# Stage-1 layer normalisation moved from the Vector engine to GpSimd, ahead of the output-bias add

A Trainium2 kernel in raw Bass, reviewed for correctness before it was run.

## The reference

~~~python
import numpy as np
import jax
import jax.numpy as jnp
def _softmax(x, axis=-1):
    return jax.nn.softmax(x, axis=axis)
def _gelu(x):
    return jax.nn.gelu(x, approximate=True)
def _silu(x):
    return jax.nn.silu(x)
def _sigmoid(x):
    return jax.nn.sigmoid(x)
def _layernorm(x, axis=-1, eps=1e-05):
    m = jnp.mean(x, axis=axis, keepdims=True)
    v = jnp.var(x, axis=axis, keepdims=True)
    return (x - m) / jnp.sqrt(v + eps)
def _scatter_add(tgt, idx, src, axis=0):
    return tgt.at[idx].add(src)
def _segment_sum(src, seg, n):
    return jax.ops.segment_sum(src, seg, n)
kernel_name = 'mk_xattn_ffn_d1_seqx_r8_43a415'
def setup_inputs(seed: int=0):
    np.random.seed(seed)
    _w = jnp.asarray
    def _rec_inputs():
        import jax
        import jax.numpy as jnp
        _rk = jax.random.key(seed)
        x = -0.0002928 + 1 * jax.random.normal(jax.random.fold_in(_rk, 1), (128, 64, 128), jnp.float32)
        _lenS = 64 - jax.random.randint(jax.random.fold_in(_rk, 7), (128,), 0, max(1, 64 // 4) + 1, jnp.int32)
        _lenS2 = 64 - jax.random.randint(jax.random.fold_in(_rk, 8), (128,), 0, max(1, 64 // 4) + 1, jnp.int32)
        _ctx_1024P = jax.random.normal(jax.random.fold_in(_rk, 11), (128, 16, 128), jnp.float32)
        _ctx_1024c = jax.random.dirichlet(jax.random.fold_in(_rk, 511), 0.3 * jnp.ones((16,), jnp.float32), (128, 64))
        _ctx_1024t = jnp.einsum('bsk,bkd->bsd', _ctx_1024c, _ctx_1024P)
        _ctx_1024t = _ctx_1024t * jax.lax.rsqrt(jnp.mean(jnp.square(_ctx_1024t)) + 1e-12) * 0.953939
        ctx_1024 = -1.39393e-06 + 0.999914 * (_ctx_1024t + 0.3 * jax.random.normal(jax.random.fold_in(_rk, 611), (128, 64, 128), jnp.float32))
        return (x, ctx_1024)
    x, ctx_1024 = _rec_inputs()
    def _L0_xattn_setup():
        import jax, jax.numpy as jnp
        import numpy as np
        D_MODEL = 128
        NUM_HEADS = 16
        D_K = D_MODEL // NUM_HEADS
        def _split_heads(x, B, S):
            return x.reshape(B, S, NUM_HEADS, D_K).transpose(0, 2, 1, 3)
        key = jax.random.key(seed)
        ks = jax.random.split(key, 12)
        B, S, D = (2, 256, D_MODEL)
        s = 1.0 / np.sqrt(D)
        inp = {'Q': jax.random.normal(ks[0], (B, S, D), jnp.float32), 'K': jax.random.normal(ks[1], (B, S, D), jnp.float32), 'V': jax.random.normal(ks[2], (B, S, D), jnp.float32), 'Wq': jax.random.normal(ks[3], (D, D), jnp.float32) * s, 'bq': jax.random.normal(ks[4], (D,), jnp.float32) * s, 'Wk': jax.random.normal(ks[5], (D, D), jnp.float32) * s, 'bk': jax.random.normal(ks[6], (D,), jnp.float32) * s, 'Wv': jax.random.normal(ks[7], (D, D), jnp.float32) * s, 'bv': jax.random.normal(ks[8], (D,), jnp.float32) * s, 'Wo': jax.random.normal(ks[9], (D, D), jnp.float32) * s, 'bo': jax.random.normal(ks[10], (D,), jnp.float32) * s}
        return inp
    _L0_xattn_all = _L0_xattn_setup()
    _L0_xattn_in = {k: v for k, v in _L0_xattn_all.items() if k in ('Wq', 'bq', 'Wk', 'bk', 'Wv', 'bv', 'Wo', 'bo')}
    del _L0_xattn_all
    def _L0_ffn_setup():
        import jax, jax.numpy as jnp
        import numpy as np
        D_MODEL, D_FF, N_EXP = (128, 512, 8)
        key = jax.random.key(seed)
        ks = jax.random.split(key, 8)
        s = lambda fan_in: 1.0 / np.sqrt(fan_in)
        x = jax.random.normal(ks[0], (4, 256, D_MODEL), dtype=jnp.float32)
        Wr = jax.random.uniform(ks[1], (N_EXP, D_MODEL), jnp.float32, -s(D_MODEL), s(D_MODEL))
        br = jax.random.uniform(ks[2], (N_EXP,), jnp.float32, -s(D_MODEL), s(D_MODEL))
        W1 = jax.random.uniform(ks[3], (N_EXP, D_FF, D_MODEL), jnp.float32, -s(D_MODEL), s(D_MODEL))
        b1 = jax.random.uniform(ks[4], (N_EXP, D_FF), jnp.float32, -s(D_MODEL), s(D_MODEL))
        W2 = jax.random.uniform(ks[5], (N_EXP, D_MODEL, D_FF), jnp.float32, -s(D_FF), s(D_FF))
        b2 = jax.random.uniform(ks[6], (N_EXP, D_MODEL), jnp.float32, -s(D_FF), s(D_FF))
        return {'x': x, 'Wr': Wr, 'br': br, 'W1': W1, 'b1': b1, 'W2': W2, 'b2': b2}
    _L0_ffn_all = _L0_ffn_setup()
    _L0_ffn_in = {k: v for k, v in _L0_ffn_all.items() if k in ('Wr', 'br', 'W1', 'b1', 'W2', 'b2')}
    del _L0_ffn_all
    return {'x': x, 'ctx_1024': ctx_1024, 'L0_xattn_Wq': _L0_xattn_in['Wq'], 'L0_xattn_bq': _L0_xattn_in['bq'], 'L0_xattn_Wk': _L0_xattn_in['Wk'], 'L0_xattn_bk': _L0_xattn_in['bk'], 'L0_xattn_Wv': _L0_xattn_in['Wv'], 'L0_xattn_bv': _L0_xattn_in['bv'], 'L0_xattn_Wo': _L0_xattn_in['Wo'], 'L0_xattn_bo': _L0_xattn_in['bo'], 'L0_ffn_Wr': _L0_ffn_in['Wr'], 'L0_ffn_br': _L0_ffn_in['br'], 'L0_ffn_W1': _L0_ffn_in['W1'], 'L0_ffn_b1': _L0_ffn_in['b1'], 'L0_ffn_W2': _L0_ffn_in['W2'], 'L0_ffn_b2': _L0_ffn_in['b2']}
def reference(x, ctx_1024, L0_xattn_Wq, L0_xattn_bq, L0_xattn_Wk, L0_xattn_bk, L0_xattn_Wv, L0_xattn_bv, L0_xattn_Wo, L0_xattn_bo, L0_ffn_Wr, L0_ffn_br, L0_ffn_W1, L0_ffn_b1, L0_ffn_W2, L0_ffn_b2):
    import jax
    import jax.numpy as jnp
    def _L0_xattn_ref(Q, K, V, Wq, bq, Wk, bk, Wv, bv, Wo, bo):
        import jax, jax.numpy as jnp
        import numpy as np
        D_MODEL = 128
        NUM_HEADS = 16
        D_K = D_MODEL // NUM_HEADS
        def _split_heads(x, B, S):
            return x.reshape(B, S, NUM_HEADS, D_K).transpose(0, 2, 1, 3)
        B, S, D = Q.shape
        q = _split_heads(Q @ Wq.T + bq, B, S)
        k = _split_heads(K @ Wk.T + bk, B, S)
        v = _split_heads(V @ Wv.T + bv, B, S)
        scale = 1.0 / np.sqrt(D_K).astype(np.float32)
        scores = jnp.einsum('bhqd,bhkd->bhqk', q, k) * scale
        probs = jax.nn.softmax(scores, axis=-1)
        out = jnp.einsum('bhqk,bhkd->bhqd', probs, v)
        out = out.transpose(0, 2, 1, 3).reshape(B, S, D)
        return out @ Wo.T + bo
    def _L0_ffn_ref(x, Wr, br, W1, b1, W2, b2):
        import jax, jax.numpy as jnp
        import numpy as np
        D_MODEL, D_FF, N_EXP = (128, 512, 8)
        B, S, D = x.shape
        xf = x.reshape(-1, D)
        logits = xf @ Wr.T + br
        expert_idx = jnp.argmax(logits, axis=-1)
        h = jax.nn.relu(jnp.einsum('td,efd->etf', xf, W1) + b1[:, None, :])
        y = jnp.einsum('etf,edf->etd', h, W2) + b2[:, None, :]
        out = y[expert_idx, jnp.arange(xf.shape[0])]
        return out.reshape(B, S, D)
    x = x + _L0_xattn_ref(_layernorm(x, axis=-1), ctx_1024, ctx_1024, L0_xattn_Wq, L0_xattn_bq, L0_xattn_Wk, L0_xattn_bk, L0_xattn_Wv, L0_xattn_bv, L0_xattn_Wo, L0_xattn_bo)
    x = x + _L0_ffn_ref(_layernorm(x, axis=-1), L0_ffn_Wr, L0_ffn_br, L0_ffn_W1, L0_ffn_b1, L0_ffn_W2, L0_ffn_b2)
    return x
_drawn_inputs = setup_inputs
def setup_inputs(seed=0):
    import zlib
    import numpy as np
    out = dict(_drawn_inputs(seed))
    spreads = {}
    factors = {'L0_xattn_bk': 8.0, 'L0_ffn_b1': 3.258}
    for name, (base, spread) in spreads.items():
        noise = np.random.default_rng([zlib.crc32(name.encode()), seed]).standard_normal(out[name].shape)
        drawn = base * np.exp(spread * noise) if base else spread * noise
        out[name] = jnp.asarray(drawn.astype(out[name].dtype))
    for name, factor in factors.items():
        out[name] = (out[name] * factor).astype(out[name].dtype)
    return out
~~~

## The kernel before

This version passed the check below.

Parts that the change does not touch are left out, as marked.

~~~python
import concourse.bass as bass
from concourse import mybir
from contextlib import ExitStack
import numpy as np
P = 128
D = 128
SEQ = 64
BATCH = 128
TOK = BATCH * SEQ
NT = TOK // P
GT = 4
NG = NT // GT
GW = GT * P
H = 16
DK = D // H
HP = H // 2
E = 8
F = 512
FC = F // P
CAP = TOK + P
NB = TOK // P + E - 1
PADS = NB - TOK // P
ROWS = E * CAP + PADS * P
ST = 8
NS = NT // ST
RR = 8
ID, MU, RS = D, D + 1, D + 2
RW = D + 4
WEW = F + FC + D
EPS = 1e-5
SCALE = float(1.0 / np.sqrt(np.float32(DK)))
C_ID, C_TRI, C_ONE, C_OWN, C_DEN, C_SEL, C_PREF, C_BASE, C_LIM, C_BLK, C_EPS, C_1H, C_END = np.cumsum(
    [0, P, P, P, 2 * DK, GT * 64, GT * P, E, E, NT, NB, 1, ST]).tolist()
(W_Q, W_K, W_V, W_BQ, W_BK, W_O, W_BV, W_BO, W_R, W_BR, W_END) = np.cumsum(
    [0, D, D, D, 1, 1, D, P, D, E, E]).tolist()
def constants():
# ... lines 37 to 41 left out
    for r in range(2):
        half = slice(SEQ * r, SEQ * r + SEQ)
        c[half, C_OWN + DK * r:C_OWN + DK * (r + 1)] = 1
        for t in range(GT):
            for z in range(2):
                c[half, C_DEN + 64 * t + 32 * z + 16 * z + DK * r + t:C_DEN + 64 * t + 32 * z + 16 * z + DK * (r + 1):GT] = 1
    for t in range(GT):
        c[:, C_SEL + P * t:C_SEL + P * (t + 1)] = (p[:, None] // DK == p[None, :] // DK) & (p[:, None] % DK == t)
    c[:, C_PREF:C_PREF + E] = E - np.arange(E)
# ... lines 51 to 57 left out
    ids = np.ascontiguousarray(np.arange(TOK, dtype=np.int32).reshape(NT, P).T)
    return c, pad, ids
L_RD = 6
L_MUL = 7
L_X1 = 8
M_BN = L_X1 + 1
M_MOM = M_BN + ST - 1
M_SEED = 17
M_INV = (18, 19)
M_TR = L_X1 + 2
M_LG = M_TR + 1
M_TOP = 20
M_HOT = 21
M_RANK = 21
M_POS = 22
M_OUT = 22
INV_STEPS = 12
RK = 2 * P + 2 * ST * E
STEPS = NT - ST + M_OUT + ST // 2
class Step:
# ... lines 78 to 80 left out
    def back(self, k):
        q, r = divmod(self.r - k, self.ring)
        return Step(self.it + q if q else self.it, r, self.ring)
    def turn(self, k):
        return self.it * (self.ring // k) + self.r // k + 1
    def batch(self, m):
        if self.r != m % ST:
            return None
        j = self.it - m // ST if m >= ST else self.it
        return None if isinstance(j, int) and not 0 <= j < NS else j
def need(eng, sem, value):
    if not isinstance(value, int) or value > 0:
        eng.wait_ge(sem, value)
def steps(eng, first, last, ring, body, peel=0, tail=0):
    lo = -(-max(first, peel) // ring)
    hi = (last - tail) // ring
# ... lines 97 to 105 left out
        body(Step(n // ring, n % ring, ring))
def each_step(body):
    for n in range(STEPS):
        body(Step(n // ST, n % ST, ST))
def build(nc, x, ctxT, wts, we, w2, con, pad, ids, out):
    f32, i32 = mybir.dt.float32, mybir.dt.int32
    ALU, ACT, AX = mybir.AluOpType, mybir.ActivationFunctionType, mybir.AxisListType
    x_v = x.rearrange("(t p) d -> p t d", p=P)
    rows = nc.dram_tensor("rows", (ROWS, RW), f32).ap()
    ctx = ExitStack()
    with ctx:
        def sb(name, *shape, dt=f32):
            return ctx.enter_context(nc.sbuf_tensor(name, list(shape), dt))
        def sem(name):
            return ctx.enter_context(nc.semaphore(name))
        def sems(name, n):
            return [sem(f"{name}{i}") for i in range(n)]
        X = sb("X", P, NT, RW)
        BIG = sb("BIG", P, 3 * TOK)
        QT = BIG[:, 0:TOK]
        KT = BIG[:, TOK:2 * TOK]
        V = BIG[:, 2 * TOK:3 * TOK]
        C = sb("C", P, C_END)
        ident = C[:, C_ID:C_ID + P]
        W = sb("W", P, W_END)
        WQ, WK, WV, WO, BV = (W[:, a:a + D] for a in (W_Q, W_K, W_V, W_O, W_BV))
        BO = W[:, W_BO:W_BO + D]
        BQK = W[:, W_BQ:W_BQ + 2]
        WR, BR = W[:, W_R:W_R + E], W[:, W_BR:W_BR + E]
        X1T = sb("X1T", P, 4, 2, P)
        STAT2, MS2 = sb("STAT2", P, ST, 6), sb("MS2", P, 4, ST)
        VAR2 = sb("VAR2", P, ST)
        HALF, Y, YY = sb("HALF", P, ST), sb("Y", P, ST), sb("YY", P, ST)
        LG, PREF = sb("LG", P, ST, E), sb("PREF", P, ST, E)
        TOP = sb("TOP", P, ST)
        HOT = sb("HOT", P, ST + 1, E, dt=mybir.dt.bfloat16)
        COUNT = sb("COUNT", P, 2, P, dt=mybir.dt.bfloat16)
        BASE = sb("BASE", P, E)
        POS = sb("POS", P, ST + 1, E)
        DEST = sb("DEST", P, ST)
        STAT, MS = sb("STAT", P, GT, 6), sb("MS", P, 4, GT)
        MV = sb("MV", P, 2, 2, GT)
        SD, RSTD = sb("SD", P, 2, GT), sb("RSTD", P, GT)
        KM = sb("KM", P, 2, HP, GW)
        SB = sb("SB", P, 2, H * SEQ)
        MX = sb("MX", P, 2, H)
        PT = sb("PT", P, 2, HP, P)
        XN = SB[:].rearrange("p r (t d) -> p (r t) d", d=D)[:, 0:2 * GT, :].rearrange("p (r t) d -> p r t d", r=2)
        XNT = SB[:, 1, :].rearrange("p (r w) -> p r w", r=2)
        CT = PT[:].rearrange("p r (k a) d -> p (r k) (a d)", k=2)
        VP = sb("VP", P, 2, 2, HP, 32)
        NUM = sb("NUM", P, 8, P)
        RD = sb("RD", P, 2, P)
        OT = sb("OT", P, 2, P)
        def big(at, *shape):
            n = int(np.prod(shape))
            v = BIG[:, at:at + n]
            if len(shape) == 2:
                v = v.rearrange("p (a b) -> p a b", a=shape[0])
            if len(shape) == 3:
                v = v.rearrange("p (a b c) -> p a b c", a=shape[0], b=shape[1])
            return v, at + n
        at = 0
        PADR, at = big(at, RW)
        CMP, at = big(at, NB * E)
        TE, at = big(at, 6, E)
        TB, at = big(at, 4, NB)
        TABI, at = big(at, 2, NB)
        TABI = TABI[0:1].bitcast(i32)
        WE, at = big(at, E, WEW)
        RT, at = big(at, RR, RW)
        RN, at = big(at, 4, P)
        XT, at = big(at, 2, P)
        km = KM[:].rearrange("p r h k -> p (r h k)")
        W2 = km[:, 0:E * F].rearrange("p (e c d) -> p e c d", e=E, c=FC)
        WS = km[:, E * F:E * F + 4 * WEW].rearrange("p (r f) -> p r f", r=4)
        HT = SB[:, 0, :].rearrange("p (r f) -> p r f", r=2)
        YO = SB[:, 1, :].rearrange("p (r d) -> p r d", r=RR)
        assert at <= 3 * TOK
        IDS = sb("IDS", P, NT, dt=i32)
        DESTI = sb("DESTI", P, ST, dt=i32)
        CNTI = sb("CNTI", 1, E, dt=i32)
        PS = ctx.enter_context(nc.psum_tensor("PS", [P, 8 * 512], f32))
        def bank(k, n=1):
            return PS[:, 512 * k:512 * (k + n)]
        con_in, w_in, ids_in, w2_in = sem("con_in"), sem("w_in"), sem("ids_in"), sem("w2_in")
        x_in, ct_in = sems("x_in", 4), sems("ct_in", 4)
        stat_done, mv_done, sd_done, rstd_done, xn_done = (sem(n) for n in ("stat_done", "mv_done", "sd_done", "rstd_done", "xn_done"))
        xt_done, xnt_ready = sem("xt_done"), sem("xnt_ready")
        q_done, k_done, v_done = sem("q_done"), sem("k_done"), sem("v_done")
        q_kept, k_kept, v_kept = sem("q_kept"), sem("k_kept"), sem("v_kept")
        bo_mm, bo_ready, xb_done = sem("bo_mm"), sem("bo_ready"), sem("xb_done")
        zeroed = sem("zeroed")
        km_in = sems("km_in", 2)
# ... lines 200 to 223 left out
        def _(sp):
            def load_group(s):
                def go(before):
                    if before:
                        sp.wait_ge(stat_done, s.n - 3)
                    sp.dma_start(X[:, bass.ds(s.n * GT, GT), 0:D], x_v[:, bass.ds(s.n * GT, GT), :]).then_inc(x_in[s.r], 16)
                    if isinstance(s.n, int) and s.n == 0:
                        sp.dma_start(C[:], con).then_inc(con_in, 16)
                        sp.dma_start(W[:], wts).then_inc(w_in, 16)
                        sp.dma_start(IDS[:], ids).then_inc(ids_in, 16)
                    if before:
                        sp.wait_ge(v_done, s.n - 3)
                        sp.wait_ge(k_done, s.n - 3)
                    sp.dma_start(CT[:, s.r, :], ctxT[:, bass.ds(s.n * GW, GW)]).then_inc(ct_in[s.r], 16)
                go(not isinstance(s.n, int) or s.n >= 4)
            steps(sp, 0, NG, 4, load_group, peel=4)
            sp.wait_ge(zeroed, 2)
            def spread(s):
                sp.wait_ge(q_kept, s.n + 1)
                sp.sem_inc(spread_go, 1)
                need(sp, s_done, GT * (s.n - 1))
                sp.sem_inc(spread_go, 1)
                at = bass.ds(s.n * GW, GW)
                for g in range(2):
                    for j in range(HP):
                        own = slice(SEQ * g + DK * j, SEQ * g + DK * (j + 1))
                        sp.dma_start(KM[own, s.r, j, :], KT[own, at]).then_inc(km_in[s.r], 16)
            steps(sp, 0, NG, 2, spread, peel=2)
            sp.wait_ge(s_done, NT)
            sp.dma_start(W2, w2).then_inc(w2_in, 16)
            sp.wait_ge(vp_done, NT)
            for r in range(2):
                sp.wait_ge(km_in[r], 16 * H * (NG // 2))
            sp.dma_start(PADR[:], pad).then_inc(padr_in, 16)
            sp.dma_start(WE[:], we).then_inc(we_in, 16)
            sp.wait_ge(padr_in, 16)
            for k in range(PADS):
                sp.dma_start(rows[E * CAP + k * P:E * CAP + (k + 1) * P, :], PADR[:]).then_inc(pads_out, 16)
            sp.wait_ge(cnt_ready, 1)
            for e in range(E):
                end = sp.value_load(CNTI[0:1, e:e + 1], min_val=0, max_val=ROWS - P)
                sp.dma_start(rows[bass.ds(end, P), :], PADR[:]).then_inc(pads_out, 16)
            sp.wait_ge(tab_ready, 1)
            sp.wait_ge(pads_out, 16 * (PADS + E))
            def load_block(s):
                whole = not isinstance(s.n, int)
                if whole or s.n < NB:
                    row = sp.value_load(TABI[0:1, 0, bass.ds(s.n, 1)], min_val=0, max_val=ROWS - P)
                    if isinstance(s.n, int) and s.n == 0:
                        for q in range(4):
                            sp.wait_ge(routed[q], 16 * NT // 4)
                    need(sp, y_out[s.r], 16 * s.it)
                    sp.dma_start(RT[:, s.r, :], rows[bass.ds(row, P), :]).then_inc(rt_in[s.r], 16)
            steps(sp, 0, NB, RR, load_block, peel=RR)
        @block.gpsimd
        def _(pool):
            nc.gpsimd.memset(KM[:], 0.0).then_inc(zeroed, 1)
            nc.gpsimd.memset(VP[:], 0.0).then_inc(zeroed, 1)
            pool.wait_ge(ids_in, 16)
            nc.gpsimd.tensor_copy(X[:, :, ID:ID + 1].bitcast(i32), IDS[:].unsqueeze(2)).then_inc(id_done, 1)
            nc.gpsimd.memset(X[:, :, RS + 1:RW], 0.0).then_inc(id_done, 1)
            pool.wait_ge(bo_ready, 1)
            def add_bias(s):
                pool.wait_ge(xn_done, s.n + 1)
                g = X[:, bass.ds(s.n * GT, GT), 0:D]
                nc.gpsimd.tensor_tensor(g, g, BO.unsqueeze(1).to_broadcast([P, GT, D]), ALU.add).then_inc(xb_done, 1)
            steps(pool, 0, NG, 2, add_bias)
            pool.wait_ge(v_kept, NG)
            pool.wait_ge(zeroed, 2)
            pool.wait_ge(id_done, 2)
            last_row, last_token = pool.to_reg(ROWS - 1), pool.to_reg(TOK - 1)
            def newton(j, first, last):
                for k in range(first, last):
                    turn, part = divmod(k, 4)
                    if part == 0:
                        op = nc.gpsimd.tensor_tensor(YY[:], Y[:], Y[:], ALU.mult)
                    elif part == 1:
                        op = nc.gpsimd.tensor_tensor(YY[:], YY[:], HALF[:], ALU.mult)
                    elif part == 2:
                        op = nc.gpsimd.tensor_tensor(YY[:], C[:, C_1H:C_1H + ST], YY[:], ALU.subtract)
                    else:
                        end = Y[:] if turn < INV_STEPS // 4 - 1 else X[:, bass.ds(j * ST, ST), RS]
                        op = nc.gpsimd.tensor_tensor(end, YY[:], Y[:], ALU.mult)
                    op.then_inc(inv_step, 1)
                    pool.wait_ge(inv_step, INV_STEPS * j + k + 1)
            def masks(s):
                if s.n < NT:
                    t = s
                    need(pool, od_done, t.n - 1)
                    for z in range(2):
                        dst = VP[:, t.r % 2].rearrange("p b (c z) m -> p (b c) z m", z=2)[:, :, z, 16 * z:16 * z + 16].rearrange("p g (r w) -> p g r w", w=DK)
                        v = V[:, bass.ds(t.n * P, P)].rearrange("p (g z w) -> p g z w", z=2, w=DK)[:, :, z, :].unsqueeze(2).to_broadcast([P, 8, 2, DK])
                        own = C[:, C_OWN:C_OWN + 2 * DK].rearrange("p (r w) -> p r w", w=DK).unsqueeze(1).to_broadcast([P, 8, 2, DK])
                        last = nc.gpsimd.tensor_tensor(dst, v, own, ALU.mult)
                    last.then_inc(vp_done, 1)
                j = s.batch(M_OUT)
                if j is not None:
                    pool.wait_ge(dest_done, j + 1)
                    for q in range(4):
                        need(pool, routed[q], 16 * (ST // 4) * j)
                    pool.sem_inc(sent, 1)
                    nc.gpsimd.tensor_copy(DESTI[:], DEST[:]).then_inc(desti_done, 1)
                    pool.wait_ge(desti_done, j + 1)
                    pool.sem_inc(sent, 1)
                j = s.batch(M_INV[0])
                if j is not None:
                    pool.wait_ge(seed_step, 4 * j + 4)
                    newton(j, 0, 6)
                j = s.batch(M_INV[1])
                if j is not None:
                    newton(j, 6, INV_STEPS)
                for t in range(ST):
                    j = s.batch(M_OUT + t // 2)
                    if j is not None:
                        pool.sem_inc(sent, 1)
                        nc.gpsimd.indirect_dma_start(
                            out=rows, out_offset=bass.IndirectOffsetOnAxis(ap=DESTI[:, t:t + 1], axis=0),
                            in_=X[:, j * ST + t, :], in_offset=None,
                            bounds_check=last_row, oob_is_err=False).then_inc(routed[t % 4], 16)
            each_step(masks)
            def home(s):
                pool.wait_ge(yo_ready, s.n + 1)
                pool.sem_inc(sent, 1)
                nc.gpsimd.indirect_dma_start(
                    out=out, out_offset=bass.IndirectOffsetOnAxis(ap=RT[:, s.r, ID:ID + 1].bitcast(i32), axis=0),
                    in_=YO[:, s.r, :], in_offset=None, bounds_check=last_token, oob_is_err=False).then_inc(y_out[s.r], 16)
            steps(pool, 0, NB, RR, home)
            for r in range(RR):
                pool.wait_ge(y_out[r], 16 * len(range(r, NB, RR)))
        @block.scalar
        def _(act):
            act.wait_ge(con_in, 16)
            def root(n, dst, src, slots, mv, sd, rstd):
                need(act, rstd, n + 1 - slots)
                act.wait_ge(mv, n + 1)
                nc.scalar.activation(dst, src, ACT.Sqrt, bias=C[:, C_EPS:C_EPS + 1]).then_inc(sd, 1)
            def keep(t):
                whole = not isinstance(t.n, int)
                if whole or t.n < NG:
                    root(t.n, SD[:, t.r, :], MV[:, t.r, 1, :], 2, mv_done, sd_done, rstd_done)
                if not whole and t.n < 1:
                    return
                s = t.back(1)
                act.wait_ge(xt_done, s.n + 1)
                need(act, q_done, s.n - 1)
                nc.scalar.copy(XNT[:, s.r, :], bank(s.r)).then_inc(xnt_ready, 1)
                if isinstance(s.n, int) and s.n == 0:
                    act.wait_ge(w_in, 16)
                act.wait_ge(k_done, s.n + 1)
                nc.scalar.activation(KT[:, bass.ds(s.n * GW, GW)], bank(4 + s.r), ACT.Identity, bias=BQK[:, 1:2]).then_inc(k_kept, 1)
                act.wait_ge(v_done, s.n + 1)
                nc.scalar.copy(V[:, bass.ds(s.n * GW, GW)], bank(6 + s.r)).then_inc(v_kept, 1)
                act.wait_ge(q_done, s.n + 1)
                nc.scalar.activation(QT[:, bass.ds(s.n * GW, GW)], bank(2 + s.r), ACT.Identity, bias=BQK[:, 0:1]).then_inc(q_kept, 1)
            steps(act, 0, NG + 1, 2, keep, peel=4, tail=1)
            def softmax(s):
                n = s.n
# ... lines 381 to 392 left out
                        nc.scalar.copy(X1T[:, i].rearrange("p t d -> p (t d)"), bank(6)[:, 2 * P:4 * P]).then_inc(x1t_ready, 1)
                if 1 <= n < NT + 1:
                    act.wait_ge(pt_done, 2 * (n - 1) + 2)
                    nc.scalar.copy(PT[:, (n - 1) % 2, 4:8, :].rearrange("p a b -> p (a b)"), bank(4)).then_inc(pt_ready, 1)
                if n < NT:
                    act.wait_ge(sub_done, n + 1)
                    nc.scalar.activation(SB[:, n % 2, :], SB[:, n % 2, :], ACT.Exp, scale=SCALE).then_inc(exp_done, 1)
            each_step(softmax)
            act.wait_ge(we_in, 16)
            act.wait_ge(tab_ready, 1)
            def ffn(s):
                whole = not isinstance(s.n, int)
                if whole or 1 <= s.n < NB + 1:
                    b = s.back(1)
                    act.wait_ge(bx_done, b.n + 1)
                    need(act, h_done, b.n - 1)
                    nc.scalar.copy(XT[:, b.r % 2, :], bank(b.r % 2)[:, 0:P]).then_inc(bxt_ready, 1)
                if whole or s.n < NB:
                    need(act, h_done, s.n - 3)
                    need(act, yx_done, s.n - 3)
                    ex = act.value_load(TABI[0:1, 1, bass.ds(s.n, 1)], min_val=0, max_val=E - 1)
                    nc.scalar.copy(WS[:, s.r % 4, :], WE[:, bass.ds(ex, 1), :].rearrange("p e f -> p (e f)")).then_inc(ws_ready, 1)
                if whole or s.n >= 2:
                    b = s.back(2)
                    act.wait_ge(hb_done, b.n + 1)
                    nc.scalar.activation(HT[:, b.r % 2, :], HT[:, b.r % 2, :], ACT.Relu).then_inc(h_ready, 1)
            steps(act, 0, NB + 2, RR, ffn, peel=RR, tail=2)
        @block.vector
        def _(dve):
            def moments(n, st, ms, mean, var, half, gap, mv, var_read):
                m0, m1, v0, v1 = (st[:, :, k] for k in (1, 4, 2, 5))
                need(dve, mv, n)
                nc.vector.tensor_tensor(ms[:, 0, :], m0, m1, ALU.add)
                nc.vector.tensor_tensor(ms[:, 1, :], v0, v1, ALU.add)
                nc.vector.tensor_tensor(ms[:, 2, :], m0, m1, ALU.subtract).then_inc(half, 1)
                dve.wait_ge(half, n + 1)
                need(dve, *var_read)
                nc.vector.tensor_scalar(mean, ms[:, 0, :], 0.5, None, ALU.mult)
                nc.vector.scalar_tensor_tensor(ms[:, 3, :], ms[:, 2, :], 0.25, ms[:, 2, :], ALU.mult, ALU.mult).then_inc(gap, 1)
                dve.wait_ge(gap, n + 1)
                nc.vector.scalar_tensor_tensor(var, ms[:, 1, :], 1.0 / D, ms[:, 3, :], ALU.mult, ALU.add).then_inc(mv, 1)
            def inverse(n, inv, root, sd, rstd, done):
                need(dve, done, n)
                dve.wait_ge(sd, n + 1)
                nc.vector.reciprocal(inv, root).then_inc(rstd, 1)
                dve.wait_ge(rstd, n + 1)
            def normalise(dst, src, mean, inv):
                return nc.vector.tensor_scalar(dst, src, mean, inv, ALU.subtract, ALU.mult)
            def stage1(s):
                whole = not isinstance(s.n, int)
                if whole or s.n < NG:
                    dve.wait_ge(x_in[s.r], 16 * (s.it + 1))
                    xg = X[:, bass.ds(s.n * GT, GT), 0:D]
                    need(dve, half_done, s.n)
                    for t in range(GT):
                        last = nc.vector.bn_stats(STAT[:, t, :], xg[:, t, :])
                    last.then_inc(stat_done, 1)
                    dve.wait_ge(stat_done, s.n + 1)
                    need(dve, xn_done, s.n - 1)
                    moments(s.n, STAT, MS, MV[:, s.r % 2, 0, :], MV[:, s.r % 2, 1, :], half_done, gap_done, mv_done, (sd_done, s.n - 1))
                if whole or 1 <= s.n < NG + 1:
                    b = s.back(1)
                    need(dve, xt_done, b.n - 1)
                    xb = X[:, bass.ds(b.n * GT, GT), 0:D]
                    inverse(b.n, RSTD[:], SD[:, b.r % 2, :], sd_done, rstd_done, xn_done)
                    for t in range(GT):
                        last = normalise(XN[:, b.r % 2, t, :], xb[:, t, :], MV[:, b.r % 2, 0, t:t + 1], RSTD[:, t:t + 1])
                    last.then_inc(xn_done, 1)
                if not whole and s.n == 1:
                    dve.wait_ge(w_in, 16)
                    dve.wait_ge(bo_mm, 1)
                    nc.vector.tensor_tensor(BO, bank(7)[:, 0:D], BO, ALU.add).then_inc(bo_ready, 1)
                    dve.wait_ge(wr_mm, 1)
                    nc.vector.scalar_tensor_tensor(WR, bank(7)[:, D:D + E], -1.0 / D, WR, ALU.mult, ALU.add).then_inc(wr_ready, 1)
            steps(dve, 0, NG + 1, 4, stage1, peel=4, tail=1)
            nc.vector.memset(HOT[:, ST, :], 0.0).then_inc(zero_row, 1)
            nc.vector.tensor_copy(COUNT[:].rearrange("p a b -> p (a b)"), C[:, C_TRI:C_TRI + 2 * P]).then_inc(zero_row, 1)
            nc.vector.tensor_copy(BASE[:], C[:, C_BASE:C_BASE + E]).then_inc(base_carry, 1)
            def stage3_early(s):
                j = s.batch(M_TOP)
                if j is not None:
                    need(dve, dest_done, j)
                    need(dve, hot_done, j)
                    dve.wait_ge(lgp_done, 4 * j + 4)
                    dve.wait_ge(inv_step, INV_STEPS * (j + 1))
                    nc.vector.tensor_tensor(PREF[:], bank(7)[:, 2 * P + ST * E * (j % 2):2 * P + ST * E * (j % 2 + 1)].rearrange("p (t e) -> p t e", e=E),
                                            X[:, bass.ds(j * ST, ST), RS:RS + 1].to_broadcast([P, ST, E]), ALU.mult).then_inc(scaled, 1)
                    dve.wait_ge(scaled, j + 1)
                    nc.vector.tensor_tensor(LG[:], PREF[:], BR.unsqueeze(1).to_broadcast([P, ST, E]), ALU.add).then_inc(lg_ready, 1)
                    dve.wait_ge(lg_ready, j + 1)
                    nc.vector.tensor_reduce(TOP[:], LG[:], axis=AX.X, op=ALU.max).then_inc(top_done, 1)
                    dve.wait_ge(top_done, j + 1)
                    nc.vector.tensor_tensor(PREF[:], LG[:], TOP[:].unsqueeze(2).to_broadcast([P, ST, E]), ALU.is_ge).then_inc(eq_done, 1)
                j = s.batch(M_HOT)
                if j is not None:
                    dve.wait_ge(eq_done, j + 1)
                    nc.vector.tensor_tensor(LG[:], PREF[:], C[:, C_PREF:C_PREF + E].unsqueeze(1).to_broadcast([P, ST, E]), ALU.mult).then_inc(pref_done, 1)
                    dve.wait_ge(pref_done, j + 1)
                    nc.vector.tensor_reduce(TOP[:], LG[:], axis=AX.X, op=ALU.max).then_inc(best_done, 1)
                    dve.wait_ge(best_done, j + 1)
                    need(dve, rank_done, j)
                    need(dve, posm_done, j)
                    nc.vector.tensor_tensor(HOT[:, 0:ST, :], LG[:], TOP[:].unsqueeze(2).to_broadcast([P, ST, E]), ALU.is_ge).then_inc(hot_done, 1)
                j = s.batch(M_POS)
                if j is not None:
                    dve.wait_ge(rank_done, j + 1)
                    dve.wait_ge(base_carry, j + 1)
                    dve.wait_ge(hot_done, j + 1)
                    need(dve, posm_done, j)
                    nc.vector.tensor_tensor(POS[:], bank(7)[:, RK:RK + (ST + 1) * E].rearrange("p (t e) -> p t e", e=E),
                                            BASE[:].unsqueeze(1).to_broadcast([P, ST + 1, E]), ALU.add).then_inc(pos_done, 1)
                    dve.wait_ge(pos_done, j + 1)
                    nc.vector.tensor_copy(BASE[:], POS[:, ST, :]).then_inc(base_carry, 1)
                    nc.vector.tensor_tensor(LG[:], POS[:, 0:ST, :], HOT[:, 0:ST, :], ALU.mult).then_inc(posm_done, 1)
                    dve.wait_ge(posm_done, j + 1)
                    need(dve, desti_done, j)
                    nc.vector.tensor_reduce(DEST[:], LG[:], axis=AX.X, op=ALU.add).then_inc(dest_done, 1)
            def stage2(s):
                n = s.n
                stage3_early(s)
                sc = bank(2 * (n % 2), 2).rearrange("p (h k) -> p h k", h=H)
                if n < NT:
                    dve.wait_ge(s_done, n + 1)
                    nc.vector.tensor_reduce(MX[:, n % 2, :], sc, axis=AX.X, op=ALU.max).then_inc(mx_done, 1)
                g, late = divmod(n - L_RD, GT)
                if late == 0 and 0 <= g < NG:
                    dve.wait_ge(od_done, GT * g + GT)
                    nc.vector.reciprocal(RD[:, g % 2, :], bank(5)[:, P * (g % 2):P * (g % 2) + P]).then_inc(rd_done, 1)
                if n < NT:
                    dve.wait_ge(mx_done, n + 1)
                    need(dve, pt_done, 2 * (n - 1))
                    nc.vector.tensor_tensor(SB[:, n % 2].rearrange("p (h k) -> p h k", h=H), sc,
                                            MX[:, n % 2, :].unsqueeze(2).to_broadcast([P, H, SEQ]), ALU.subtract).then_inc(sub_done, 1)
                need(dve, rdx_done, min(n - L_MUL + 1, NT))
                need(dve, wo_done, min(n - L_X1 + 1, NT))
# ... lines 528 to 535 left out
                if 0 <= m < NT:
                    dve.wait_ge(num_kept, m + 1)
                    nc.vector.tensor_tensor(OT[:, m % 2, :], bank(7)[:, 0:P], NUM[:, m % 8, :], ALU.mult).then_inc(ot_ready, 1)
                m = n - L_X1
                if 0 <= m < NT:
                    nc.vector.tensor_tensor(X[:, m, 0:D], bank(7)[:, P:2 * P], X[:, m, 0:D], ALU.add).then_inc(x1_done, 1)
                stage3_late(s)
            def stage3_late(s):
                for t in range(ST):
                    j = s.batch(M_BN + t)
                    if j is not None:
                        if isinstance(s.n, int):
                            dve.wait_ge(x1_done, j * ST + t + 1)
                        x1 = X[:, bass.ds(j * ST + t, 1), 0:D].rearrange("p a d -> p (a d)")
                        nc.vector.bn_stats(STAT2[:, t, :], x1).then_inc(stat2, 1)
                j = s.batch(M_MOM)
                if j is not None:
                    dve.wait_ge(stat2, ST * j + ST)
                    moments(j, STAT2, MS2, X[:, bass.ds(j * ST, ST), MU], VAR2[:], half2, gap2, mv2, (inv_step, INV_STEPS * j))
                j = s.batch(M_SEED)
                if j is not None:
                    dve.wait_ge(mv2, j + 1)
                    nc.vector.tensor_scalar(VAR2[:], VAR2[:], EPS, None, ALU.add).then_inc(seed_step, 1)
                    dve.wait_ge(seed_step, 4 * j + 1)
                    nc.vector.tensor_scalar(YY[:].bitcast(i32), VAR2[:].bitcast(i32), 1, None, ALU.logical_shift_right).then_inc(seed_step, 1)
                    dve.wait_ge(seed_step, 4 * j + 2)
                    nc.vector.tensor_scalar(Y[:].bitcast(i32), YY[:].bitcast(i32), -1.0, float(0x5f3759df), ALU.mult, ALU.add).then_inc(seed_step, 1)
                    dve.wait_ge(seed_step, 4 * j + 3)
                    nc.vector.tensor_scalar(HALF[:], VAR2[:], 0.5, None, ALU.mult).then_inc(seed_step, 1)
                    dve.wait_ge(seed_step, 4 * j + 4)
            dve.wait_ge(xb_done, NG)
            each_step(stage2)
            for r in range(2):
                dve.wait_ge(km_in[r], 16 * H * (NG // 2))
            dve.wait_ge(vp_done, NT)
            dve.wait_ge(base_carry, NS + 1)
# ... lines 572 to 577 left out
            def row(k):
                return TE[0:1, k, :]
            link(nc.vector.tensor_tensor(row(0), BASE[0:1, :], C[0:1, C_BASE:C_BASE + E], ALU.subtract))
            cm = CMP[0:1, 0:E * NT].rearrange("p (e m) -> p e m", e=E)
            link(nc.vector.tensor_tensor(cm, row(0).unsqueeze(2).to_broadcast([1, E, NT]),
                                         C[0:1, C_LIM:C_LIM + NT].unsqueeze(1).to_broadcast([1, E, NT]), ALU.is_gt))
            link(nc.vector.tensor_reduce(row(1), cm, axis=AX.X, op=ALU.add))
            src, dst = 1, 2
            for d in (1, 2, 4):
                link(nc.vector.tensor_copy(TE[0:1, dst, 0:d], TE[0:1, src, 0:d]))
                link(nc.vector.tensor_tensor(TE[0:1, dst, d:E], TE[0:1, src, d:E], TE[0:1, src, 0:E - d], ALU.add))
                src, dst = dst, dst + 1
            past = CMP[0:1, :].rearrange("p (i e) -> p i e", e=E)
# ... lines 591 to 601 left out
            def ffn(s):
                whole = not isinstance(s.n, int)
                if whole or s.n < NB:
                    need(dve, bx_done, s.n - 3)
                    dve.wait_ge(rt_in[s.r], 16 * (s.it + 1))
                    nc.vector.tensor_scalar(RN[:, s.r % 4, :], RT[:, s.r, 0:D], RT[:, s.r, MU:MU + 1], RT[:, s.r, RS:RS + 1],
                                            ALU.subtract, ALU.mult).then_inc(rn_done, 1)
                if whole or 2 <= s.n < NB + 2:
                    b = s.back(2)
                    dve.wait_ge(h_done, b.n + 1)
                    need(dve, y_done, b.n - 1)
                    nc.vector.tensor_tensor(HT[:, b.r % 2, :].rearrange("p (c t) -> p c t", c=FC),
                                            bank(2 + b.r % 2).rearrange("p (c t) -> p c t", c=FC),
                                            WS[:, b.r % 4, F:F + FC].unsqueeze(2).to_broadcast([P, FC, P]),
                                            ALU.add).then_inc(hb_done, 1)
                if whole or s.n >= 3:
                    b = s.back(3)
                    need(dve, y_out[b.r], 16 * b.it)
                    dve.wait_ge(y_done, b.n + 1)
                    nc.vector.tensor_tensor(YO[:, b.r, :], bank(4 + b.r % 2)[:, 0:D],
                                            WS[:, b.r % 4, F + FC:WEW], ALU.add).then_inc(yx_done, 1)
                    dve.wait_ge(yx_done, b.n + 1)
                    nc.vector.tensor_tensor(YO[:, b.r, :], YO[:, b.r, :], RT[:, b.r, 0:D], ALU.add).then_inc(yo_ready, 1)
            steps(dve, 0, NB + 3, RR, ffn, peel=RR, tail=3)
        @block.tensor
        def _(pe):
            pe.wait_ge(con_in, 16)
            pe.wait_ge(w_in, 16)
            nc.tensor.matmul(bank(7)[:, 0:D], BV, WO, start=True, stop=True).then_inc(bo_mm, 1)
            pe.wait_ge(bo_ready, 1)
            nc.tensor.matmul(bank(7)[:, D:D + E], C[:, C_ONE:C_ONE + P], WR, start=True, stop=True).then_inc(wr_mm, 1)
            def stage1(s):
                pe.wait_ge(ct_in[s.r], 16 * (s.it + 1))
                need(pe, k_kept, s.n - 1)
                nc.tensor.matmul(bank(4 + s.r % 2), WK, CT[:, s.r, :], start=True, stop=True).then_inc(k_done, 1)
                pe.wait_ge(xn_done, s.n + 1)
                need(pe, xnt_ready, s.n - 1)
                for t in range(GT):
                    last = nc.tensor.transpose(bank(s.r % 2)[:, t * P:(t + 1) * P], XN[:, s.r % 2, t, :], ident)
                last.then_inc(xt_done, 1)
                need(pe, v_kept, s.n - 1)
                if isinstance(s.n, int) and s.n == 1:
                    pe.wait_ge(bo_ready, 1)
                    pe.wait_ge(wr_ready, 1)
                for b in range(2 * GT):
# ... lines 647 to 654 left out
            steps(pe, 0, NG, 4, stage1, peel=4)
            pe.wait_ge(q_kept, NG)
            pe.wait_ge(v_kept, NG)
            ones = C[:, C_DEN:C_DEN + 64 * GT].rearrange("p (t z m) -> p t z m", t=GT, z=2)
            def transposes(n, half):
# ... lines 660 to 755 left out
            pe.wait_ge(pt_ready, 2 * NT)
            pe.wait_ge(rd_done, NG)
            pe.wait_ge(w2_in, 16)
            pe.wait_ge(tab_ready, 1)
# ... lines 760 to 792 left out
def kernel(x, ctx_1024, L0_xattn_Wq, L0_xattn_bq, L0_xattn_Wk, L0_xattn_bk, L0_xattn_Wv, L0_xattn_bv,
# ... lines 794 to 815 left out
    args = [nc.dram_tensor("in_" + k, a.shape, mybir.dt.from_np(a.dtype), kind="ExternalInput").ap()
            for k, a in arrays.items()]
    out = nc.dram_tensor("out", (TOK, D), mybir.dt.float32, kind="ExternalOutput").ap()
# ... lines 819 to 822 left out
~~~

## The change

The first layer norm's subtract-and-scale for each group of four tiles moves off the Vector engine, which keeps the statistics and the reciprocal, and onto GpSimd, which already adds the output bias to the same rows. GpSimd runs one group ahead: it normalises group n, then adds the bias to group n-1. `RSTD` gets two slots so that the Vector engine can compute the next reciprocal while GpSimd still reads the last one. The Vector engine no longer waits for its own reciprocal or for the transposes.

~~~diff
--- before.py
+++ after.py
@@ -144,9 +144,9 @@
         POS = sb("POS", P, ST + 1, E)
         DEST = sb("DEST", P, ST)
         STAT, MS = sb("STAT", P, GT, 6), sb("MS", P, 4, GT)
         MV = sb("MV", P, 2, 2, GT)
-        SD, RSTD = sb("SD", P, 2, GT), sb("RSTD", P, GT)
+        SD, RSTD = sb("SD", P, 2, GT), sb("RSTD", P, 2, GT)
         KM = sb("KM", P, 2, HP, GW)
         SB = sb("SB", P, 2, H * SEQ)
         MX = sb("MX", P, 2, H)
         PT = sb("PT", P, 2, HP, P)
@@ -281,14 +281,24 @@
             nc.gpsimd.memset(VP[:], 0.0).then_inc(zeroed, 1)
             pool.wait_ge(ids_in, 16)
             nc.gpsimd.tensor_copy(X[:, :, ID:ID + 1].bitcast(i32), IDS[:].unsqueeze(2)).then_inc(id_done, 1)
             nc.gpsimd.memset(X[:, :, RS + 1:RW], 0.0).then_inc(id_done, 1)
-            pool.wait_ge(bo_ready, 1)
-            def add_bias(s):
-                pool.wait_ge(xn_done, s.n + 1)
-                g = X[:, bass.ds(s.n * GT, GT), 0:D]
-                nc.gpsimd.tensor_tensor(g, g, BO.unsqueeze(1).to_broadcast([P, GT, D]), ALU.add).then_inc(xb_done, 1)
-            steps(pool, 0, NG, 2, add_bias)
+            def normalise(n):
+                if n < NG:
+                    pool.wait_ge(rstd_done, n + 1)
+                    need(pool, xt_done, n - 1)
+                    for t in range(GT):
+                        last = nc.gpsimd.tensor_scalar(XN[:, n % 2, t, :], X[:, n * GT + t, 0:D], MV[:, n % 2, 0, t:t + 1],
+                                                       RSTD[:, n % 2, t:t + 1], ALU.subtract, ALU.mult)
+                    last.then_inc(xn_done, 1)
+                if n >= 1:
+                    if n == 1:
+                        pool.wait_ge(bo_ready, 1)
+                    pool.wait_ge(xn_done, n)
+                    g = X[:, (n - 1) * GT:n * GT, 0:D]
+                    nc.gpsimd.tensor_tensor(g, g, BO.unsqueeze(1).to_broadcast([P, GT, D]), ALU.add).then_inc(xb_done, 1)
+            for n in range(NG + 1):
+                normalise(n)
             pool.wait_ge(v_kept, NG)
             pool.wait_ge(zeroed, 2)
             pool.wait_ge(id_done, 2)
             last_row, last_token = pool.to_reg(ROWS - 1), pool.to_reg(TOK - 1)
@@ -431,14 +441,11 @@
                 nc.vector.scalar_tensor_tensor(ms[:, 3, :], ms[:, 2, :], 0.25, ms[:, 2, :], ALU.mult, ALU.mult).then_inc(gap, 1)
                 dve.wait_ge(gap, n + 1)
                 nc.vector.scalar_tensor_tensor(var, ms[:, 1, :], 1.0 / D, ms[:, 3, :], ALU.mult, ALU.add).then_inc(mv, 1)
             def inverse(n, inv, root, sd, rstd, done):
-                need(dve, done, n)
+                need(dve, *done)
                 dve.wait_ge(sd, n + 1)
                 nc.vector.reciprocal(inv, root).then_inc(rstd, 1)
-                dve.wait_ge(rstd, n + 1)
-            def normalise(dst, src, mean, inv):
-                return nc.vector.tensor_scalar(dst, src, mean, inv, ALU.subtract, ALU.mult)
             def stage1(s):
                 whole = not isinstance(s.n, int)
                 if whole or s.n < NG:
                     dve.wait_ge(x_in[s.r], 16 * (s.it + 1))
@@ -451,14 +458,9 @@
                     need(dve, xn_done, s.n - 1)
                     moments(s.n, STAT, MS, MV[:, s.r % 2, 0, :], MV[:, s.r % 2, 1, :], half_done, gap_done, mv_done, (sd_done, s.n - 1))
                 if whole or 1 <= s.n < NG + 1:
                     b = s.back(1)
-                    need(dve, xt_done, b.n - 1)
-                    xb = X[:, bass.ds(b.n * GT, GT), 0:D]
-                    inverse(b.n, RSTD[:], SD[:, b.r % 2, :], sd_done, rstd_done, xn_done)
-                    for t in range(GT):
-                        last = normalise(XN[:, b.r % 2, t, :], xb[:, t, :], MV[:, b.r % 2, 0, t:t + 1], RSTD[:, t:t + 1])
-                    last.then_inc(xn_done, 1)
+                    inverse(b.n, RSTD[:, b.r % 2, :], SD[:, b.r % 2, :], sd_done, rstd_done, (xn_done, b.n - 1))
                 if not whole and s.n == 1:
                     dve.wait_ge(w_in, 16)
                     dve.wait_ge(bo_mm, 1)
                     nc.vector.tensor_tensor(BO, bank(7)[:, 0:D], BO, ALU.add).then_inc(bo_ready, 1)
~~~

## The check

The check is the build for the chip, then a run in the instruction-level simulator with its race detector on. The run must end, and the outputs must be finite and agree with the reference within bounds. The ways it can end:

A. it passes
B. a data race: two accesses to the same memory (SBUF, PSUM or DRAM) that nothing orders, a PSUM bank conflict among them
C. a semaphore race: a wait that different increments can meet, or an increment or clear that is not ordered with a wait and can change what the wait sees
D. deadlock or hang: instructions wait on each other for ever, whether the build finds the cycle, the simulator stops, or the run times out
E. NaN or inf turns up in an output or on the way
F. wrong values: finite, but they differ from the reference by more than the check allows
G. a read of memory that was never written or still holds another tile's data, or an access out of bounds
H. the build refuses the kernel: no space, an operand or instruction that the hardware rules do not allow, or a check of the builder such as low-precision accumulation
I. the chip stops the program with an error

## The review, before the run

**RSTD.** The DVE writes slot `b.r % 2` and GpSimd reads slot `n % 2`; ring 4 keeps the parity equal. The read follows `pool.wait_ge(rstd_done, n + 1)`. The rewrite for group b follows `need(dve, *done)` with `(xn_done, b.n - 1)`, so group b-2 has been normalised. The dropped self-wait on `rstd` is not missed, because no DVE instruction reads `RSTD` now.

**MV.** The mean is written before the `gap` and `mv` steps, hence before the reciprocal on the same in-order engine. `rstd_done` therefore covers it for GpSimd. `moments(s.n)` overwrites the slot only after `need(dve, xn_done, s.n - 1)`, which means group n-2 is done, exactly two slots back. The variance half still waits for `sd_done`.

**SD.** `root` waits for `rstd` at n-1, so the reciprocal of n-2 has read its slot. Unchanged.

**XN.** GpSimd writes slot `n % 2` after `need(pool, xt_done, n - 1)`, when the transposes of n-2 have finished. PE reads after `xn_done` n+1. Only the last of the four operations increments; `masks` already relies on this for GpSimd with `vp_done`. The write-after-write on a slot is covered by the wait `xn_done >= n-1` in the previous call.

**SB alias.** `XN` is `SB[:, 0]`, later written by DVE in stage 2. `dve.wait_ge(xb_done, NG)` follows every normalise and bias add, and `s_done` follows the PE transposes. Losing the DVE wait on `xt_done` opens nothing.

**X.** GpSimd now reads DMA-written rows without waiting for `x_in`. The chain DVE wait, `bn_stats`, `mv_done`, `sd_done`, `rstd_done` orders it. The bias add to n-1 waits for `xn_done >= n`, which covers all four reads of n-1. The add also follows `bn_stats` of that group through `rstd_done`. The ID and RS+1 columns do not overlap `0:D`.

**Counts.** n runs 0 to 16. There are 16 increments of `xn_done` and 16 of `xb_done`, matching `NG`. `rstd_done` reaches 16 in the DVE tail step 16. Each of these semaphores has one incrementing engine, so no wait can be met by a foreign increment.

**Deadlock.**
- DVE step n needs `xn_done` n-1, which is normalise n-2. That needs `rstd_done` n-1, given in DVE step n-1.
- ACT issues `root(n)` before it waits for `xt_done` n, while DVE issues moments n before inverse n-1, so that pair is consistent.
- At n=1 GpSimd waits first for `rstd_done` 2, given in DVE step 2, which needs only normalise 0. `bo_ready` comes in DVE step 1 and depends on PE's first matmul, not on GpSimd.
- An x load for group n waits for PE group n-4, whose chain reaches only DVE step n-3.
- `ids_in` depends on no GpSimd work.

**Shapes, space, numerics.** Source and destination are [128, 128] fp32. Both scalars are [128, 1] fp32, the same dtype. `RSTD` grows by 16 bytes; a total near 207,000 bytes stays below the roughly 208 KiB usable. The arithmetic is the same fp32 subtract then multiply, and no operand is in PSUM, which GpSimd cannot reach.

**GpSimd ordering.** The Trainium skill's GPSIMD Engine Reference warns that the cores are not ordered against each other across partitions. Every access here stays within its own partition and dependent steps have waits.

**Least trusted.** `nc.gpsimd.tensor_scalar` with two pointer scalars is a form the visible kernel had not used on this engine. The Newton steps use `tensor_tensor` with a constant column instead. Nothing in the documented rules refuses it, but that is the remaining risk.

Chances: A 87%, B 4%, C 1%, D 2%, E 0.5%, F 1%, G 0.5%, H 3.5%, I 0.5%.

Forecast: A

## The result

The version passed the check. It also gave the right result on a Trainium2 chip.

## An earlier try

An earlier version of this change failed with a data race:

~~~text
RaceCondition: Single-core race (core 0)
WRITE(X) without proper synchronization with prior op READ(X) which is Pool instruction #10, but this WRITE is only synchronized with Pool instructions through #4.
Prior Instruction I-1002 :  PL TensorScalarPtr out=[dt.float32@SB_set:[[2048, 128], [1, 128]]] in=[dt.float32@X_set:[[8448, 128], [1, 128]], dt.float32@MV_set:[[16, 128], [1, 1]], dt.float32@RSTD_set:[[8, 128], [1, 1]]] op0=AluOpType.subtract reverse0=False op1=AluOpType.mult reverse1=False apply_transpose=False is_tensor_scalar_addr=False is_scalar_tensor_tensor=False is_tensor_tensor_scan=False negate_second_output=False 
Current Instruction I-1007 :  PL TensorTensor wait:S[bo_ready]>=1 out=[dt.float32@X_set:[[8448, 128], [132, 4], [1, 128]]] in=[dt.float32@X_set:[[8448, 128], [132, 4], [1, 128]], dt.float32@W_set+642:[[786, 128], [0, 4], [1, 128]]] op=AluOpType.add  update:S[xb_done]++1
~~~

From that version to this one:

~~~diff
--- before.py
+++ after.py
@@ -276,33 +276,34 @@
                     sp.dma_start(RT[:, s.r, :], rows[bass.ds(row, P), :]).then_inc(rt_in[s.r], 16)
             steps(sp, 0, NB, RR, load_block, peel=RR)
         @block.gpsimd
         def _(pool):
             nc.gpsimd.memset(KM[:], 0.0).then_inc(zeroed, 1)
             nc.gpsimd.memset(VP[:], 0.0).then_inc(zeroed, 1)
             pool.wait_ge(ids_in, 16)
             nc.gpsimd.tensor_copy(X[:, :, ID:ID + 1].bitcast(i32), IDS[:].unsqueeze(2)).then_inc(id_done, 1)
             nc.gpsimd.memset(X[:, :, RS + 1:RW], 0.0).then_inc(id_done, 1)
-            def normalise(s):
-                pool.wait_ge(rstd_done, s.n + 1)
-                pool.sem_inc(sent, 1)
-                need(pool, xt_done, s.n - 1)
-                pool.sem_inc(sent, 1)
-                for t in range(GT):
-                    row = X[:, bass.ds(s.n * GT + t, 1), 0:D].rearrange("p a d -> p (a d)")
-                    last = nc.gpsimd.tensor_scalar(XN[:, s.r % 2, t, :], row, MV[:, s.r % 2, 0, t:t + 1], RSTD[:, s.r % 2, t:t + 1],
-                                                   ALU.subtract, ALU.mult)
-                last.then_inc(xn_done, 1)
-                if isinstance(s.n, int) and s.n == 0:
-                    pool.wait_ge(bo_ready, 1)
-                g = X[:, bass.ds(s.n * GT, GT), 0:D]
-                nc.gpsimd.tensor_tensor(g, g, BO.unsqueeze(1).to_broadcast([P, GT, D]), ALU.add).then_inc(xb_done, 1)
-            steps(pool, 0, NG, 2, normalise, peel=2)
+            def normalise(n):
+                if n < NG:
+                    pool.wait_ge(rstd_done, n + 1)
+                    need(pool, xt_done, n - 1)
+                    for t in range(GT):
+                        last = nc.gpsimd.tensor_scalar(XN[:, n % 2, t, :], X[:, n * GT + t, 0:D], MV[:, n % 2, 0, t:t + 1],
+                                                       RSTD[:, n % 2, t:t + 1], ALU.subtract, ALU.mult)
+                    last.then_inc(xn_done, 1)
+                if n >= 1:
+                    if n == 1:
+                        pool.wait_ge(bo_ready, 1)
+                    pool.wait_ge(xn_done, n)
+                    g = X[:, (n - 1) * GT:n * GT, 0:D]
+                    nc.gpsimd.tensor_tensor(g, g, BO.unsqueeze(1).to_broadcast([P, GT, D]), ALU.add).then_inc(xb_done, 1)
+            for n in range(NG + 1):
+                normalise(n)
             pool.wait_ge(v_kept, NG)
             pool.wait_ge(zeroed, 2)
             pool.wait_ge(id_done, 2)
             last_row, last_token = pool.to_reg(ROWS - 1), pool.to_reg(TOK - 1)
             def newton(j, first, last):
                 for k in range(first, last):
                     turn, part = divmod(k, 4)
                     if part == 0:
                         op = nc.gpsimd.tensor_tensor(YY[:], Y[:], Y[:], ALU.mult)
~~~

## Which parts matter

Each of these was run through the same check:

- the change without its part at lines 285 to 290 (from `pool.wait_ge(bo_ready, 1)`) of the kernel before: deadlocked ("DeadlockException: Deadlock detected! / simulate(): machine quiescent with 41 timeline(s) still parked — deadlock: /   core 0 I-10073: parked on SemWait { wait: SyncWait { sync_type: semaphore, id: 116, ant_name: Some("xn_done"), wait_mode: sem_ge_reg, wait_value: None, wait_reg: Some("Pool_tmp_1007") }, receive_overhead_ns: 8 }")

## Why

**Read of `X` before the in-place bias add.** This is the riskiest place, and the earlier try decides it. There GpSimd normalised a group and at once added the bias to the same rows, with no wait on its own reads. The detector named the pair: a Pool `TensorScalarPtr` that reads `X`, `MV` and `RSTD`, and a Pool `TensorTensor` that writes `X` and waits only for `bo_ready`. In that version only group 0's add waits for `bo_ready`, and neither access shows an offset into `X`, so both belong to group 0. Both span the same 128 partitions of one engine, and program order still did not count.

This version issues `pool.wait_ge(xn_done, n)` before the add to group n-1. `xn_done` reaches n when the last `tensor_scalar` of group n-1 completes. The detector accepted that as covering the three before it.

**The producer of `xn_done` moved with the work.** In the run without the new Pool code, Pool keeps the old `add_bias`, whose first line is `pool.wait_ge(xn_done, s.n + 1)`. The only increment in the printed old code was the DVE's `last.then_inc(xn_done, 1)`, which the rest of the change deletes. The printed code then holds no increment for that wait, and the run ended with Pool parked on `xn_done`. This is a missing producer, not a cycle.

**`RSTD`.** The DVE writes slot `b.r % 2` after `need(dve, *done)` with `(xn_done, b.n - 1)`, so the normalise of b-2, the last reader of that slot, is finished. GpSimd reads after `pool.wait_ge(rstd_done, n + 1)`. With one slot and the same wait, the reciprocal of the last group, 15, could overwrite what normalise 14 still reads; for the earlier groups `need(dve, xn_done, s.n - 1)` ahead of `moments` in the same step already covers normalise b-1. A wait for `b.n + 1` would hold the reciprocal of b until normalise b, which itself waits for that reciprocal. Neither was run.

**`MV`.** The DVE writes the mean of group n in step n, and the reciprocal of n comes in step n+1 on the same engine, so `rstd_done` covers it. The rewrite follows `need(dve, xn_done, s.n - 1)`, which means group n-2 has been normalised.

**`XN`.** GpSimd writes a slot after `need(pool, xt_done, n - 1)`, so PE has transposed group n-2. PE reads after `pe.wait_ge(xn_done, s.n + 1)`. `XN` lies in `SB[:, 0]`, which stage 2 writes only after `dve.wait_ge(xb_done, NG)`.

**Progress.** At n=1 GpSimd waits for `rstd_done` 2, given in DVE step 2. That step needs `xn_done` 1, which normalise 0 has already supplied. `bo_ready` comes in DVE step 1 and needs nothing from GpSimd. Sixteen increments each of `xn_done` and `xb_done` match `NG`.

**Numbers.** The arithmetic is still fp32 subtract then multiply, with two fp32 [128, 1] scalars. The build accepted this form on GpSimd, and the outputs agreed with the reference.

**Not settled.** Between the earlier try and this version four things changed: the wait was added, the add was shifted by one group, the loop was unrolled, and the `sent` increments between waits were dropped. Adding only the wait was not run. Whether the shift saves time was not run either.

## On a chip

This version also gave the right result on a Trainium2 chip, so the pass was borne out there. The earlier try's unordered read and write were not run on a chip as far as shown; the Trainium skill's GPSIMD Engine Reference reports stale reads only where one core reads partitions that a different core wrote. It also says that a core starts the next instruction as soon as it finishes its share of the last, which suggests that this same-partition pair keeps its order on silicon, but no run shown settles that.

## The review in hindsight

The forecast was right. The step that decided it is "The bias add to n-1 waits for `xn_done >= n`, which covers all four reads of n-1": the earlier try, which lacks that wait, failed on exactly this pair.

The argument under "GpSimd ordering" is weaker than it looks. "Every access here stays within its own partition" would have held for the failed version too, yet the detector refused it. The first half answers the cross-core hazard that the page describes; for the detector it is the second half, "dependent steps have waits", that carries the point.

One count is off. "An x load for group n waits for PE group n-4" attaches the `v_done` wait to the wrong transfer. The x load's own line is `sp.wait_ge(stat_done, s.n - 3)`, and the `v_done` and `k_done` waits stand after it, before the `CT` load. SP runs in order, so the x load of group n also stands behind the waits of group n-1, `v_done` and `k_done` at n-4, which reach PE group n-5. That dependence is weaker than the one the review gave, so the conclusion stands.

The doubt about `nc.gpsimd.tensor_scalar` with two pointer scalars was fair to raise; the build and both runs closed it.

## What to carry to other kernels

When a read moves onto the engine that later overwrites the same rows, the cross-engine wait that used to order the two is easily dropped as no longer needed, and in the earlier try the race detector did not accept GpSimd program order in its place. Look for a wait on the completion of the last read before the write, even when both touch the same partitions. When work changes engine, list every wait on the semaphore it used to increment and find the new increment; without it the run hangs.
